# A change to a kernel

A Trainium2 kernel in raw Bass. Each change is traced through the code before it is run; then its result is given, and at the end why.

## The inputs

From the reference program:

~~~python
kernel_name = 'mk_seq_preln_d1_jaxref_r4_021d00'
~~~

The reference program's inputs, by name, type and shape:

~~~text
L0_attn_x: float32 [4, 2048, 256]
L0_attn_w_qkv: float32 [768, 256]
L0_attn_b_qkv: float32 [768]
L0_attn_w_o: float32 [256, 256]
L0_attn_b_o: float32 [256]
L0_ffn_w_gate: float32 [8, 256]
L0_ffn_w1: float32 [8, 256, 128]
L0_ffn_w2: float32 [8, 128, 256]
L0_ffn_w3: float32 [8, 256, 128]
L0_ffn_sw1: float32 [256, 256]
L0_ffn_sw2: float32 [256, 256]
L0_ffn_sw3: float32 [256, 256]
L0_ffn_expert_bias: float32 [8]
~~~

## The kernel

This version passes the check below. Parts that the changes do not touch are left out, as marked.

~~~python
from contextlib import ExitStack, nullcontext
import concourse.bass as bass
from concourse import mybir
F32, BF16, I32 = mybir.dt.float32, mybir.dt.bfloat16, mybir.dt.int32
ALU, ACT, AX = mybir.AluOpType, mybir.ActivationFunctionType, mybir.AxisListType
ds = bass.ds
B, L, D, H = 4, 2048, 256, 16
C = D // H
P = 128
TOK = B * L
TILES = TOK // P
GT = 4
GN = GT * P
GROUPS = TOK // GN
GPB = L // GN
DH = D // P
KT = L // P
HEADS = B * H
HPH = P // C
HID, NE, NG = 128, 8, 4
# ... lines 21 to 26 left out
NORM_UP = 1.02
def bcast(ap, pos, n):
    ap = ap.unsqueeze(pos)
    shape = list(ap.shape)
    shape[pos] = n
    return ap.broadcast_to(shape)
def wait_apart(eng, count, value, mark):
    eng.wait_ge(count, value)
    eng.sem_inc(mark, 1)
def flat(ap):
    return ap.rearrange("p a d -> p (a d)")
def qkv_stage(nc, sb, sem, ps, m):
# ... lines 39 to 45 stand in the diff
        vst = sb(ctx, "vst", [P, 2, H, GT, C], F32)
# ... lines 47 to 54 stand in the diff
        bn, aggr, veps_ready, rstd_ready, xln_ready = (sem("a_bn"), sem("a_aggr"), sem("a_veps_ready"), sem("a_rstd_ready"),
# ... lines 56 to 70 stand in the diff
            def load_x(b):
                for c in range(GPB):
                    sp.dma_start(m.x[:, ds((b * GPB + c) * GT, GT), :], m.xg[ds(b * GPB + c, 1)].rearrange("o p t d -> p (o t) d")).then_inc(x_ld, 16)
            def store_qk(b):
                for c in range(GPB):
                    for j in range(4):
                        wait_apart(sp, split_ready, b * (GPB * 4) + (c * 4 + j + 3), mark)
# ... lines 78 to 84 stand in the diff
                    sp.dma_start(m.v_dram[:, ds(b * H, H), c * GT * C:(c + 1) * GT * C],
                                 vst[:, c % 2, :, :, :].rearrange("p h t c -> p h (t c)")).then_inc(stored[c % 2], 16)
            load_x(0)
            with sp.Fori(0, B - 1) as b:
                wait_apart(sp, x_ld, b * (16 * GPB) + 16 * GPB, mark)
                load_x(b + 1)
                store_qk(b)
            store_qk(B - 1)
            for u in range(2):
                sp.wait_ge(stored[u], 96 * (GROUPS // 2 + 1))
            sp.wait_ge(fin, 4)
            for b in range(B):
                sp.dma_start(m.kmax_dram[b * H:(b + 1) * H, :].rearrange("(j h) n -> h j n", j=2), krow[:, :, :]).then_inc(k_stored, 16)
            sp.wait_ge(k_stored, 16 * B)
        @block.gpsimd
        def _(pool):
            def norm(g, c):
                wait_apart(pool, aggr, g + 1, mark)
                nc.gpsimd.tensor_scalar(veps[:, :], mv[:, c % 2, :, 1], EPS, None, ALU.add).then_inc(veps_ready, 1)
                pool.wait_ge(veps_ready, g + 1)
                nc.gpsimd.tensor_tensor(m.rstd1[:, ds(g * GT, GT)], veps[:, :], m.mhalf[:, 0:GT], ALU.pow).then_inc(rstd_ready, 1)
# ... lines 106 to 117 stand in the diff
                    g = b * GPB + c
                    if not (last and c == GPB - 1):
                        norm(g + 1, (c + 1) % GPB)
                    project(g, b, c)
# ... lines 122 to 133 stand in the diff
                    last = nc.vector.bn_stats(st6[:, c % 2, t, :], flat(m.x[:, ds(g * GT + t, 1), :]))
                last.then_inc(bn, 1)
                wait_apart(dve, bn, g + 1, mark)
                for t in range(GT):
                    last = nc.vector.bn_aggr(mv[:, c % 2, t, :], st6[:, c % 2, t, :])
# ... lines 139 to 186 stand in the diff
            dve.wait_ge(fin, 4)
# ... lines 188 to 255 stand in the diff
def attention_stage(nc, sb_of, sem_of, ps, m, exact):
    run = "_exact" if exact else ""
    def sem(name):
        return sem_of(name + run)
    def sb(ctx, name, shape, dt):
        return sb_of(ctx, name + run, shape, dt)
    def when_needed(eng):
# ... lines 263 to 267 left out
    STEPS = 4 * KT
    slot = [s % 3 for s in range(STEPS - 1)] + [1]
    back_to = [next(d for d in range(1, STEPS) if slot[(s - d) % STEPS] == slot[s]) for s in range(STEPS)]
    with ExitStack() as ctx:
# ... lines 272 to 274 left out
        vst = sb(ctx, "vst_b", [P, 2, KT * C], F32)
# ... lines 276 to 286 left out
        setup, mark = sem("b_setup"), sem("b_mark")
# ... lines 288 to 296 left out
        else:
            kept, fin, worst_turned = sem("b_kept"), sem("b_fin"), sem("b_worst_turned")
# ... lines 299 to 302 left out
        block = ctx.enter_context(nc.Block())
        @block.sync
        def _(sp):
            def load(n, u):
                row = 0
                for s, times in Q_GROUPS:
                    src = m.scr[0][s, ds(n * C, C), :]
                    sp.dma_start(qs[u][row:row + times * C, :], bcast(src, 0, times) if times > 1 else src).then_inc(qk_ld[u], 16)
                    row += times * C
                row = 0
                for s, parts in K_RUNS:
                    sp.dma_start(ks[u][row:row + parts * C, :], m.scr[1][s:s + parts, ds(n * C, C), :]).then_inc(qk_ld[u], 16)
                    row += parts * C
                sp.dma_start(vst[:, u, :], m.v_dram[:, ds(n, 1), :].rearrange("p o c -> p (o c)")).then_inc(v_ld[u], 16)
                if not exact:
                    sp.dma_start(qs[u][SR:SR + 1, :], m.qn_dram[ds(n, 1), :]).then_inc(qk_ld[u], 16)
                    sp.dma_start(ks[u][SR:SR + 1, :], m.kmax_dram[ds(n, 1), :]).then_inc(qk_ld[u], 16)
            def put_shift(n, u):
                if exact:
                    wait_apart(sp, shift_ready, n + 1, mark)
                    for a in range(2):
                        sp.dma_start(qs[u][SR + a:SR + a + 1, :], shift[:, u, a, :]).then_inc(shift_ld[u], 16)
            def store(n, u):
                wait_apart(sp, hd_done, n + 1, mark)
                for j in range(4):
                    sp.dma_start(m.heads_dram[ds(n * C, C), j * 512:(j + 1) * 512],
                                 hout[32 * j + C:32 * (j + 1), u, :]).then_inc(hd_stored[u], 16)
            def turn(i, first):
                for u in range(2):
                    put_shift(2 * i + (u - 2), u)
                    wait_apart(sp, sc_done, i * STEPS + (u - 1) * 2 * KT, mark)
                    load(2 * i + u, u)
                    if not (first and u == 0):
                        store(2 * i + (u - 3), 1 - u)
# ... lines 337 to 352 left out
        def _(pool):
            def stage_v(i, u):
                wait_apart(pool, v_ld[u], i * 16 + 16, mark)
                nc.gpsimd.tensor_copy(vs[:, u, :, C:2 * C], vst[:, u, :].rearrange("p (t c) -> p t c", c=C)).then_inc(v_staged, 1)
            with when_needed(pool):
                nc.gpsimd.memset(vs[:, :, :, 0:C], 1.0).then_inc(setup, 1)
                for u in range(2):
                    stage_v(0, u)
                with pool.Fori(1, PAIRS) as i:
                    for u in range(2):
                        wait_apart(pool, pv_done, i * (2 * KT) + (u - 1) * KT + PS, mark)
                        stage_v(i, u)
        @block.vector
        def _(dve):
# ... lines 367 to 393 left out
            def pair(i, last):
                for u in range(2):
                    n = 2 * i + u
                    if exact and not (last and u == 1):
                        row_max(n + 1, i + u, 1 - u)
                    finish(n, i, u)
            with when_needed(dve):
                for count, free in ((pv_done, PS), (o_evac, 2), (hd_stored[0], 64), (hd_stored[1], 64)):
                    dve.sem_inc(count, free)
                if exact:
                    for u in range(2):
                        nc.vector.memset(ks[u][SR:stack, :], 1.0).then_inc(setup, 1)
                    for count, free in ((mx_red, 1), (shift_ld[0], 32), (shift_ld[1], 32)):
                        dve.sem_inc(count, free)
# ... lines 408 to 412 left out
            if not exact:
                dve.wait_ge(kept, HEADS)
                nc.vector.reduce_max(worst[:, :], rcmax[:, :], AX.X).then_inc(fin, 1)
                dve.wait_ge(worst_turned, 1)
                nc.vector.reduce_max(verdict[:, 0:1], sc[0][0:1, 0, 0:P], AX.X).then_inc(fin, 1)
                dve.wait_ge(fin, 2)
                nc.vector.tensor_scalar(verdict[:, 1:2], verdict[:, 0:1], 1.0 / LEAST_SUM, None, ALU.is_le).then_inc(fin, 1)
                dve.wait_ge(fin, 3)
                nc.vector.tensor_scalar(m.flag[:, :], verdict[:, 1:2], -1.0, 1.0, ALU.mult, ALU.add).then_inc(fin, 1)
                dve.wait_ge(fin, 4)
        @block.scalar
        def _(act):
            with when_needed(act):
                with act.Fori(0, PAIRS) as i:
                    for s in range(STEPS):
                        if s % 2 == 0:
                            act.wait_ge(pv_done, i * (2 * KT) + s // 2 + 1)
                        act.wait_ge(sc_done, i * STEPS + s + 1)
                        half = s % 2
                        nc.scalar.activation(probs[:, s // 2 % PS, half * (L // 2):(half + 1) * (L // 2)], sc[slot[s]],
                                             ACT.Exp, scale=SCALE).then_inc(exp_done, 1)
        @block.tensor
        def _(pe):
            def max_scores(n, i, u):
# ... lines 437 to 444 left out
                nc.tensor.transpose(ob[u][0:KT, 0:P], rowmax[:, :], m.ident[:, :]).then_inc(rowT, 1)
                pe.wait_ge(shift_ld[u], i * 32 + 64)
                pe.wait_ge(shift_ready, n + 1)
            def scores(i, s, first):
                i, s, first = (i, s, first) if s < STEPS else (i + 1, s - STEPS, False)
                u, kt, half = s // (2 * KT), s // 2 % KT, s % 2
# ... lines 451 to 471 left out
            def pair(i, first, last):
                for t in range(2 * KT):
                    for s in (2 * t + 3, 2 * t + 4):
                        if not (last and s >= STEPS):
                            scores(i, s, first)
                    values(i, t // KT, t % KT)
            with when_needed(pe):
# ... lines 479 to 482 left out
                with pe.Fori(1, PAIRS - 1) as i:
                    pair(i, False, False)
                pair(PAIRS - 1, False, True)
            if not exact:
                pe.wait_ge(fin, 1)
                nc.tensor.transpose(sc[0][0:1, 0, 0:P], worst[:, :], m.ident[:, :]).then_inc(worst_turned, 1)
def dense_stage(nc, sb, sem, ps, m):
    with ExitStack() as ctx:
        hT = sb(ctx, "hT", [P, 2, DH, GN], F32)
# ... lines 492 to 498 stand in the diff
        th = sb(ctx, "th", [P, DH, GN], F32)
        gT = sb(ctx, "gT", [P, DH, GN], F32)
        y = sb(ctx, "y", [P, 2, GT, D], F32)
        hT_ld0, hT_ld1, xb_ready, ln1_ready, t1_ready = sem("c_hT_ld0"), sem("c_hT_ld1"), sem("c_xb_ready"), sem("c_ln1_ready"), sem("c_t1_ready")
        pj_done, x1_ready = sem("c_pj_done"), sem("c_x1_ready")
        bn, aggr, veps_ready, rstd_ready, xf_ready = (sem("c_bn"), sem("c_aggr"), sem("c_veps_ready"), sem("c_rstd_ready"),
                                                      sem("c_xf_ready"))
        ftr_done, fT_ready, lg_done, lg_evac = sem("c_ftr_done"), sem("c_fT_ready"), sem("c_lg_done"), sem("c_lg_evac")
        ab_done, th_ready, sg_ready, g_ready = sem("c_ab_done"), sem("c_th_ready"), sem("c_sg_ready"), sem("c_g_ready")
# ... lines 508 to 529 stand in the diff
            def load_heads(b, c):
                sp.dma_start(hT[:, c % 2, :, :], m.heads_dram[ds(b * D, D), c * GN:(c + 1) * GN]
                             .rearrange("(k p) n -> p k n", p=P)).then_inc(hT_ld[c % 2], 16)
            def store_out(g, u):
                wait_apart(sp, y_ready, g + 2, mark)
                sp.dma_start(m.og[ds(g, 1)].rearrange("o p t d -> p (o t) d"), y[:, u, :, :]).then_inc(stored, 16)
                wait_apart(sp, stored, g * 16 + 48, mark)
            def batch(b, last):
                for c in range(GPB):
                    if not (last and c >= GPB - 2):
                        wait_apart(sp, pj_done, b * GPB + (c + 2), mark)
                        load_heads(b + (c + 2) // GPB, (c + 2) % GPB)
                    store_out(b * GPB + c, c % 2)
            load_heads(0, 0)
            load_heads(0, 1)
            with sp.Fori(0, B - 1) as b:
                batch(b, False)
# ... lines 547 to 554 stand in the diff
                    g = b * GPB + c
                    pool.wait_ge(x1_ready, g + 1)
                    nc.gpsimd.tensor_tensor(xb[:, :, :], m.x[:, ds(g * GT, GT), :], bcast(m.bo[:, :], 1, GT), ALU.add).then_inc(xb_ready, 1)
                    wait_apart(pool, aggr, g + 1, mark)
                    nc.gpsimd.tensor_scalar(veps[:, :], mv[:, c % 2, :, 1], EPS, None, ALU.add).then_inc(veps_ready, 1)
                    pool.wait_ge(veps_ready, g + 1)
                    nc.gpsimd.tensor_tensor(m.rstd2[:, ds(g * GT, GT)], veps[:, :], m.mhalf[:, 0:GT], ALU.pow).then_inc(rstd_ready, 1)
# ... lines 562 to 574 stand in the diff
            with act.Fori(0, GROUPS) as g:
                feed(g, None)
        @block.vector
        def _(dve):
            nc.vector.tensor_scalar(m.sw2h[:, :, :], m.sw2[:, :, :], 0.5, None, ALU.mult).then_inc(half_ready, 1)
            def join(g, u):
                for t in range(GT):
                    last = nc.vector.tensor_scalar(t1[:, t, :], flat(m.x[:, ds(g * GT + t, 1), :]),
# ... lines 583 to 586 left out
                nc.vector.tensor_tensor(t1[:, :, :], t1[:, :, :], xb[:, :, :], ALU.add).then_inc(t1_ready, 1)
                dve.wait_ge(t1_ready, g + 1)
                dve.wait_ge(pj_done, g + 2)
                nc.vector.tensor_tensor(m.x[:, ds(g * GT, GT), :], t1[:, :, :], pj, ALU.add).then_inc(x1_ready, 1)
                wait_apart(dve, x1_ready, g + 2, mark)
                for t in range(GT):
                    last = nc.vector.bn_stats(st6[:, t, :], flat(m.x[:, ds(g * GT + t, 1), :]))
                last.then_inc(bn, 1)
                wait_apart(dve, bn, g + 1, mark)
                for t in range(GT):
                    last = nc.vector.bn_aggr(mv[:, u, t, :], st6[:, t, :])
                last.then_inc(aggr, 1)
                dve.wait_ge(aggr, g + 1)
                nc.vector.tensor_copy(m.stat2[:, ds(g * GT, GT), :], mv[:, u, :, :]).then_inc(kept, 1)
# ... lines 601 to 610 stand in the diff
                                                   op0=ALU.add, op1=ALU.mult).then_inc(sg_ready, 1)
                    dve.wait_ge(sg_ready, g * DH + k + 1)
                    if k == 0:
# ... lines 614 to 641 stand in the diff
                            last = nc.tensor.matmul(ab[h][:, o, :], w[:, k, h * P:(h + 1) * P], fT[:, k, :], start=(k == 0), stop=(k == DH - 1))
                    last.then_inc(ab_done, 1)
                pe.wait_ge(y_ready, g + 1)
                for t in range(GT):
# ... lines 646 to 658 stand in the diff
    QT = 2
    STEPS = TILES // QT
    BIG = 3.0e38
    with ExitStack() as ctx:
        w1 = sb(ctx, "w1", [P, DH, NE, HID], F32)
        w3 = sb(ctx, "w3", [P, DH, NE, HID], F32)
        w2 = sb(ctx, "w2", [P, NE, D], F32)
# ... lines 666 to 668 left out
        rest = RT * JE * 3 // 2
# ... lines 670 to 703 left out
        ab = ps[0:NE, 0:2, :]
# ... lines 705 to 711 left out
        block = ctx.enter_context(nc.Block())
        @block.sync
        def _(sp):
            for dst, src in ((w1, m.w1_dram), (w3, m.w3_dram)):
                for k in range(DH):
                    sp.dma_start(dst[:, k, :, :], src[:, k * P:(k + 1) * P, :].rearrange("e p h -> p e h")).then_inc(w_ld, 16)
            sp.dma_start(w2[:, :, :], m.w2_dram.rearrange("e p d -> p e d")).then_inc(w_ld, 16)
            sp.dma_start(rows[:, :], m.out_rows).then_inc(rows_ld, 16)
            sp.wait_ge(arow_ready, 1)
            for u in range(2):
                sp.dma_start(a2[u * JE:(u + 1) * JE, :], arow[:, :].rearrange("j (e h) -> j e h", h=HID)).then_inc(a_ld, 16)
            sp.wait_ge(final_ready, 1)
            sp.dma_start(m.out_rows, final[:, :]).then_inc(out_st, 16)
            sp.wait_ge(out_st, 16)
        @block.gpsimd
        def _(pool):
            nc.gpsimd.memset(ad[:, :, :], 0.0).then_inc(tabs_ready, 1)
            pool.wait_ge(ohw_ready, 1)
            quarter = RT // 4
            for i in range(4):
                s = slice(i * quarter, (i + 1) * quarter)
                nc.gpsimd.tensor_tensor(ohw[:, s, :, :], bcast(ohkw[:, :, :, :].rearrange("p t k e -> p (t k) e")[:, s, :], 3, NE),
                                        bcast(span[:, s, :], 2, NE), ALU.mult).then_inc(ohw_ready, 1)
        @block.scalar
        def _(act):
            act.wait_ge(shifted, 1)
            nc.scalar.activation(s8[0][:, :, :], s8[0][:, :, :], ACT.Exp).then_inc(exped, 1)
            with act.Fori(0, STEPS // 2) as i:
                for u in range(2):
                    q = 2 * i + u
                    act.wait_ge(oh_tr, q + 1)
                    act.wait_ge(a_done, q + 1)
                    nc.scalar.copy(ohT[:, u, :, :].rearrange("p t n -> p (t n)"), trb[u][:, 0:QT * P]).then_inc(ohT_ready, 1)
                    act.wait_ge(z_ready, q + 1)
                    act.wait_ge(sil_ready, q + 1)
                    nc.scalar.activation(th[:, u, :, :], z[:, u, :, :], ACT.Tanh, scale=0.5).then_inc(th_ready, 1)
        @block.vector
        def _(dve):
            for count, free in ((a_done, 2), (sil_ready, 2), (sum_done, 2), (z_ready, 0), (ohT_ready, 2)):
                if free:
                    dve.sem_inc(count, free)
# ... lines 753 to 759 left out
            lg = m.logits[:, :, :]
# ... lines 761 to 769 left out
            biased = s8[2]
# ... lines 771 to 824 left out
            with dve.Fori(0, STEPS // 2) as i:
                for u in range(2):
                    q = 2 * i + u
                    dve.wait_ge(a_done, q + 3)
                    V.tensor_tensor(z[:, u, :, :], ab2[u].rearrange("p (r h) -> p r h", h=HID),
                                    bcast(m.flatwk(wk, q), 2, HID), ALU.mult).then_inc(z_ready, 1)
                    dve.wait_ge(th_ready, q + 1)
                    dve.wait_ge(sum_done, q + 1)
                    V.scalar_tensor_tensor(out=sil[:, u, :, :], in0=th[:, u, :, :], scalar=1.0, in1=z[:, u, :, :],
                                           op0=ALU.add, op1=ALU.mult).then_inc(sil_ready, 1)
            dve.wait_ge(g_done, 1)
            V.tensor_tensor(hT[:, :, :], gb.rearrange("p j e -> p e j"), bT[:, :, :], ALU.mult).then_inc(h_ready, 1)
            dve.wait_ge(rows_ld, 16)
            dve.wait_ge(o_done, 1)
            V.tensor_tensor(final[:, :], rows[:, :], ob, ALU.add).then_inc(final_ready, 1)
        @block.tensor
        def _(pe):
# ... lines 842 to 896 left out
def preln_attention_moe(nc, x, w_qkvT, b_qk, b_v, w_oT, b_o, w_gateT, w1, w2, w3, sw1T, sw2T, sw3T, expert_bias,
                        ident, headsum, iota, upto, rowno, out):
    m = Memory()
    with ExitStack() as outer:
        def sb(ctx, name, shape, dt):
            return ctx.enter_context(nc.sbuf_tensor(name, shape, dt))
        def sem(name):
            return outer.enter_context(nc.semaphore(name))
        outer_sb = lambda name, shape, dt: sb(outer, name, shape, dt)
        ps = outer.enter_context(nc.psum_tensor("ps", [P, 8, 512], F32))
# ... lines 907 to 912 left out
        m.wqkv = outer_sb("wqkv", [P, DH, 3 * D], F32)
# ... lines 914 to 916 left out
        m.sw2h = m.wqkv[:, :, 0:D]
        m.sw3 = outer_sb("sw3", [P, DH, D], F32)
        m.wg = outer_sb("wg", [P, DH, NE], F32)
        m.bqk = outer_sb("bqk", [P, 4], F32)
        m.bv = outer_sb("bv", [P, D], F32)
        m.bo = outer_sb("bo", [P, D], F32)
        m.ebias = outer_sb("ebias", [P, NE], F32)
        m.ident = outer_sb("ident", [P, P], F32)
        m.identb = outer_sb("identb", [P, P], BF16)
        headsum_f = outer_sb("headsum_f", [P, HPH], F32)
        m.headsum = outer_sb("headsum", [P, HPH], BF16)
# ... lines 928 to 933 stand in the diff
        m.flag = outer_sb("flag", [1, 1], I32)
        m.scr = [nc.dram_tensor(f"{n}_parts", [3, B * D, L], BF16, kind="Internal").ap() for n in ("q", "k")]
        m.qn_dram = nc.dram_tensor("q_norms", [B * H, L], BF16, kind="Internal").ap()
        m.kmax_dram = nc.dram_tensor("k_largest", [B * H, L], BF16, kind="Internal").ap()
        m.v_dram = nc.dram_tensor("v", [P, B * H, KT * C], F32, kind="Internal").ap()
        m.heads_dram = nc.dram_tensor("heads", [B * D, L], F32, kind="Internal").ap()
# ... lines 940 to 958 left out
        with nc.Block() as block:
            @block.sync
            def _(sp):
                for dst, src in m.loads:
                    sp.dma_start(dst, src).then_inc(w_ld, 16)
            @block.vector
            def _(dve):
# ... lines 966 to 971 stand in the diff
                dve.wait_ge(fill, 1)
        qkv_stage(nc, sb, sem, ps, m)
        attention_stage(nc, sb, sem, ps, m, exact=False)
        attention_stage(nc, sb, sem, ps, m, exact=True)
        dense_stage(nc, sb, sem, ps, m)
        routed_stage(nc, sb, sem, ps, m)
def kernel(**inputs):
# ... lines 979 to 983 left out
    turned = lambda name: np.ascontiguousarray(whole[name].T)
# ... lines 985 to 1004 left out
~~~

## The check

Each version is built for the chip and then run in the instruction-level simulator with its race detector on. The run must end, and the outputs must be finite and agree with the reference within bounds. A version can fail by a data race, a semaphore race, a deadlock, NaN or inf, wrong values, a read of memory that it has not written, or a refusal by the build. The simulator fills memory that was never written with NaN and refuses most reads of bytes that still belong to an earlier tile. The race detector takes semaphore waits and drains, with what follows from them, as order. Queue order serves between TensorE's matmuls and transposes, except in the row-tile case below; on another engine it does not order a compute instruction's write after an earlier compute instruction's read, whatever the distance. It also counts as data races, when nothing orders them, two engines on one PSUM bank and 32-partition quadrant, reads included; two matmuls from different row tiles of one tiling mode into one bank and quadrant; and two Pool instructions in which different Q7 cores both read or both write the same 16 partitions, the cores being counted from each operand's start partition. A wait on an engine's compute instruction covers its earlier compute instructions. Most reads of SBUF or PSUM bytes last written under another tensor's name are refused, padding included.

## Change 1, to the kernel above

~~~diff
--- before.py
+++ after.py
@@ -39,7 +39,7 @@
     with ExitStack() as ctx:
         xln = sb(ctx, "xln", [P, 2, GT, D], F32)
         xT = sb(ctx, "xT", [P, 2, DH, GN], F32)
-        r = sb(ctx, "r", [P, 2, GN], F32)
+        r = sb(ctx, "r", [P, 4, GN], F32)
         r1 = sb(ctx, "r1", [P, 2, GN], F32)
         split = sb(ctx, "split", [P, 2, 4, 3, GN], BF16)
         sq = sb(ctx, "sq", [P, 4, GN], BF16)
@@ -47,8 +47,10 @@
         st6 = sb(ctx, "st6", [P, 2, GT, 6], F32)
         mv = sb(ctx, "mv", [P, 2, GT, 2], F32)
         veps = sb(ctx, "veps", [P, GT], F32)
+        q2 = sb(ctx, "q2", [HPH, 2, GN], F32)
         qn = sb(ctx, "qn", [HPH, 2, 2, GN], BF16)
         nmax = sb(ctx, "nmax", [HPH, 2, GROUPS], F32)
+        kmax2 = sb(ctx, "kmax2", [HPH, 2], F32)
         kmax = sb(ctx, "kmax", [HPH, 2], F32)
         krow = xln[0:HPH, :, :, :].rearrange("h u t d -> h (u t d)").bitcast(BF16)[:, 0:2 * L].rearrange("h (a n) -> h a n", a=2)
         x_ld, kept, mark = sem("a_x_ld"), sem("a_kept"), sem("a_mark")
@@ -56,15 +58,16 @@
                                                        sem("a_xln_ready"))
         tr_done, xT_ready, qk_done, v_done, v_evac = (sem("a_tr_done"), sem("a_xT_ready"), sem("a_qk_done"), sem("a_v_done"),
                                                       sem("a_v_evac"))
-        r_ready, hi_ready, r1_ready, mid_ready, split_ready = (sem("a_r_ready"), sem("a_hi_ready"), sem("a_r1_ready"),
-                                                               sem("a_mid_ready"), sem("a_split_ready"))
+        r_ready, r1_ready, mid_ready, split_ready = sem("a_r_ready"), sem("a_r1_ready"), sem("a_mid_ready"), sem("a_split_ready")
+        q2_ready, qn_ready = sem("a_q2_ready"), sem("a_qn_ready")
         stored = [sem("a_stored0"), sem("a_stored1")]
         sq_ready, nrm_done, nrm_red = sem("a_sq_ready"), sem("a_nrm_done"), sem("a_nrm_red")
         fin, k_stored = sem("a_fin"), sem("a_k_stored")
+        kmax_red = sem("a_kmax_red")
         tr = ps[:, 0:2, :]
         qkb = ps[:, 2:4, :]
         vb = ps[:, 4:6, :].rearrange("p a (t d) -> p a t d", t=2)
-        nb = ps[0:HPH, 6, :]
+        nb = [ps[0:HPH, 6, :], ps[0:HPH, 7, :]]
         block = ctx.enter_context(nc.Block())
         @block.sync
         def _(sp):
@@ -78,7 +81,7 @@
                         sp.dma_start(m.scr[j // 2][:, ds(b * D + (j % 2) * P, P), c * GN:(c + 1) * GN]
                                      .rearrange("s p n -> p s n"),
                                      split[:, c % 2, j, :, :]).then_inc(stored[c % 2], 16)
-                    wait_apart(sp, nrm_red, b * (4 * GPB) + (4 * c + 3), mark)
+                    wait_apart(sp, qn_ready, b * (2 * GPB) + (2 * c + 4), mark)
                     sp.dma_start(m.qn_dram[ds(b * H, H), c * GN:(c + 1) * GN].rearrange("(j h) n -> h j n", j=2),
                                  qn[:, c % 2, :, :]).then_inc(stored[c % 2], 16)
                     wait_apart(sp, v_evac, b * GPB + (c + 2), mark)
@@ -106,12 +109,15 @@
             def project(g, b, c):
                 for j in range(4):
                     n = g * 4 + j
-                    pool.wait_ge(r1_ready, n + 3)
+                    pool.wait_ge(r1_ready, n + 5)
                     wait_apart(pool, stored[c % 2], b * 192 + 96 * (c // 2 + 1), mark)
                     nc.gpsimd.tensor_copy(split[:, c % 2, j, 1, :], r1[:, j % 2, :]).then_inc(mid_ready, 1)
                     pool.wait_ge(mid_ready, n + 1)
                     nc.gpsimd.tensor_tensor(split[:, c % 2, j, 2, :], r1[:, j % 2, :], split[:, c % 2, j, 1, :],
                                             ALU.subtract).then_inc(split_ready, 1)
+                for j in range(2):
+                    pool.wait_ge(q2_ready, g * 2 + j + 1)
+                    nc.gpsimd.tensor_tensor(qn[:, c % 2, j, :], q2[:, j, :], bcast(m.half[0:HPH, 0], 1, GN), ALU.pow).then_inc(qn_ready, 1)
             norm(0, 0)
             def batch(b, last):
                 for c in range(GPB):
@@ -122,12 +128,14 @@
             with pool.Fori(0, B - 1) as b:
                 batch(b, False)
             batch(B - 1, True)
+            pool.wait_ge(fin, 2)
+            nc.gpsimd.tensor_tensor(kmax[:, :], kmax2[:, :], bcast(m.half[0:HPH, 0], 1, 2), ALU.pow).then_inc(fin, 1)
         @block.vector
         def _(dve):
-            for count, free in ((r_ready, 2), (r1_ready, 2), (split_ready, 2), (xT_ready, 1), (v_done, 2), (v_evac, 1),
-                                (nrm_done, 4), (nrm_red, 1), (tr_done, 2), (stored[0], 96), (stored[1], 96)):
+            for count, free in ((r_ready, 4), (r1_ready, 4), (split_ready, 2), (xT_ready, 1), (v_done, 2), (v_evac, 1),
+                                (nrm_done, 4), (nrm_red, 2), (qn_ready, 2), (tr_done, 2), (stored[0], 96), (stored[1], 96)):
                 dve.sem_inc(count, free)
-            def norm(g, b, c):
+            def statistics(g, b, c):
                 if c == 0:
                     wait_apart(dve, x_ld, b * (16 * GPB) + 16 * GPB, mark)
                 for t in range(GT):
@@ -139,48 +147,56 @@
                 last.then_inc(aggr, 1)
                 dve.wait_ge(aggr, g + 1)
                 nc.vector.tensor_copy(m.stat1[:, ds(g * GT, GT), :], mv[:, c % 2, :, :]).then_inc(kept, 1)
+            def normalise(g, c):
                 dve.wait_ge(tr_done, g + 1)
                 dve.wait_ge(rstd_ready, g + 1)
                 for t in range(GT):
                     nc.vector.tensor_scalar(xln[:, c % 2, t, :], flat(m.x[:, ds(g * GT + t, 1), :]),
                                             mv[:, c % 2, t, 0:1], m.rstd1[:, ds(g * GT + t, 1)],
                                             ALU.subtract, ALU.mult).then_inc(xln_ready, 1)
-            def project(g, b, c):
-                dve.wait_ge(stored[c % 2], b * 192 + 96 * (c // 2 + 1))
+            def parts(g, c):
                 for j in range(4):
                     n = g * 4 + j
-                    dve.wait_ge(r_ready, n + 3)
-                    nc.vector.tensor_copy(split[:, c % 2, j, 0, :], r[:, j % 2, :]).then_inc(hi_ready, 1)
-                    dve.wait_ge(hi_ready, n + 1)
+                    dve.wait_ge(r_ready, n + 5)
                     dve.wait_ge(split_ready, n + 1)
-                    nc.vector.tensor_tensor(r1[:, j % 2, :], r[:, j % 2, :], split[:, c % 2, j, 0, :],
+                    nc.vector.tensor_tensor(r1[:, j % 2, :], r[:, j, :], split[:, c % 2, j, 0, :],
                                             ALU.subtract).then_inc(r1_ready, 1)
                     dve.wait_ge(nrm_done, n + 1)
                     nc.vector.tensor_tensor(sq[:, j, :], split[:, c % 2, j, 0, :], split[:, c % 2, j, 0, :],
                                             ALU.mult).then_inc(sq_ready, 1)
+            def rest(g, b, c):
                 dve.wait_ge(v_done, g + 3)
-                for a in range(2):
-                    for t in range(2):
-                        last = nc.vector.tensor_tensor(
-                            vst[:, c % 2, :, 2 * a + t, :],
-                            vb[:, a, t, :].rearrange("p (h c) -> p h c", c=C),
-                            m.bv[:, :].rearrange("p (h c) -> p h c", c=C), ALU.add)
-                last.then_inc(v_evac, 1)
-                for j in range(2, 4):
+                dve.wait_ge(stored[c % 2], b * 192 + 96 * (c // 2 + 1))
+                nc.vector.tensor_tensor(vst[:, c % 2, :, :, :], vb.rearrange("p a t (h c) -> p h (a t) c", c=C),
+                                        bcast(m.bv[:, :].rearrange("p (h c) -> p h c", c=C), 2, GT), ALU.add).then_inc(v_evac, 1)
+                for j in range(4):
                     dve.wait_ge(nrm_done, g * 4 + j + 5)
-                    nc.vector.reduce_max(nmax[:, j - 2, ds(g, 1)], nb, AX.X).then_inc(nrm_red, 1)
-            norm(0, 0, 0)
+                    if j < 2:
+                        dve.wait_ge(qn_ready, g * 2 + j + 1)
+                        nc.vector.tensor_scalar(q2[:, j, :], nb[j % 2], NORM_UP, None, ALU.mult).then_inc(nrm_red, 1)
+                        dve.wait_ge(nrm_red, g * 4 + j + 3)
+                        dve.sem_inc(q2_ready, 1)
+                    else:
+                        nc.vector.reduce_max(nmax[:, j - 2, ds(g, 1)], nb[j % 2], AX.X).then_inc(nrm_red, 1)
+            statistics(0, 0, 0)
+            normalise(0, 0)
             def batch(b, last):
                 for c in range(GPB):
                     g = b * GPB + c
-                    if not (last and c == GPB - 1):
-                        norm(g + 1, b + (c + 1) // GPB, (c + 1) % GPB)
-                    project(g, b, c)
+                    more = not (last and c == GPB - 1)
+                    if more:
+                        statistics(g + 1, b + (c + 1) // GPB, (c + 1) % GPB)
+                    parts(g, c)
+                    if more:
+                        normalise(g + 1, (c + 1) % GPB)
+                    rest(g, b, c)
             with dve.Fori(0, B - 1) as b:
                 batch(b, False)
             batch(B - 1, True)
-            dve.wait_ge(nrm_red, GROUPS * 4 + 1)
-            nc.vector.reduce_max(kmax[:, :], nmax[:, :, :], AX.X).then_inc(fin, 1)
+            dve.wait_ge(nrm_red, GROUPS * 4 + 2)
+            nc.vector.reduce_max(kmax[:, :], nmax[:, :, :], AX.X).then_inc(kmax_red, 1)
+            dve.wait_ge(kmax_red, 1)
+            nc.vector.tensor_scalar(kmax2[:, :], kmax[:, :], NORM_UP, None, ALU.mult).then_inc(fin, 1)
             nc.vector.memset(krow[:, :, :], -1.0).then_inc(fin, 1)
             dve.wait_ge(fin, 3)
             nc.vector.tensor_tensor(krow[:, :, :], krow[:, :, :], bcast(kmax[:, :], 2, L), ALU.mult).then_inc(fin, 1)
@@ -188,68 +204,67 @@
             dve.wait_ge(kept, GROUPS)
         @block.scalar
         def _(act):
-            def norm(g, c):
+            def turned(g, c):
                 act.wait_ge(tr_done, g + 3)
                 act.wait_ge(v_done, g + 1)
                 nc.scalar.copy(xT[:, c % 2, 0, :], tr[:, 0, :])
                 nc.scalar.copy(xT[:, c % 2, 1, :], tr[:, 1, :]).then_inc(xT_ready, 1)
-            def project(g, b, c):
+            def biased(g, b, c):
+                act.wait_ge(stored[c % 2], b * 192 + 96 * (c // 2 + 1))
                 for j in range(4):
                     n = g * 4 + j
                     act.wait_ge(qk_done, n + 1)
                     act.wait_ge(r1_ready, n + 1)
-                    nc.scalar.activation(r[:, j % 2, :], qkb[:, j % 2, :], ACT.Identity,
-                                         bias=m.bqk[:, j:j + 1]).then_inc(r_ready, 1)
-                act.wait_ge(stored[c % 2], b * 192 + 96 * (c // 2 + 1))
-                for j in range(2):
-                    act.wait_ge(nrm_done, g * 4 + j + 5)
-                    nc.scalar.activation(qn[:, c % 2, j, :], nb, ACT.Sqrt, scale=NORM_UP).then_inc(nrm_red, 1)
+                    nc.scalar.activation(split[:, c % 2, j, 0, :], qkb[:, j % 2, :], ACT.Identity, bias=m.bqk[:, j:j + 1])
+                    nc.scalar.activation(r[:, j, :], qkb[:, j % 2, :], ACT.Identity, bias=m.bqk[:, j:j + 1]).then_inc(r_ready, 1)
+            turned(0, 0)
+            def batch(b, last):
+                for c in range(GPB):
+                    g = b * GPB + c
+                    biased(g, b, c)
+                    if not (last and c == GPB - 1):
+                        turned(g + 1, (c + 1) % GPB)
+            with act.Fori(0, B - 1) as b:
+                batch(b, False)
+            batch(B - 1, True)
+        @block.tensor
+        def _(pe):
+            def norm(g, c):
+                pe.wait_ge(xT_ready, g + 1)
+                for t in range(GT):
+                    pe.wait_ge(xln_ready, g * GT + t + 1)
+                    for k in range(DH):
+                        last = nc.tensor.transpose(tr[:, k, t * P:(t + 1) * P], xln[:, c % 2, t, k * P:(k + 1) * P], m.ident[:, :])
+                last.then_inc(tr_done, 1)
+            def qk(g, c):
+                pe.wait_ge(xT_ready, g + 2)
+                for j in range(4):
+                    pe.wait_ge(r_ready, g * 4 + j + 3)
+                    for k in range(DH):
+                        last = nc.tensor.matmul(qkb[:, j % 2, :], m.wqkv[:, k, j * P:(j + 1) * P], xT[:, c % 2, k, :],
+                                                start=(k == 0), stop=(k == DH - 1))
+                    last.then_inc(qk_done, 1)
+            def v(g, c):
+                pe.wait_ge(v_evac, g + 1)
+                for t in range(GT):
+                    for k in range(DH):
+                        last = nc.tensor.matmul(vb[:, t // 2, t % 2, :], xT[:, c % 2, k, t * P:(t + 1) * P],
+                                                m.wqkv[:, k, 2 * D:3 * D], start=(k == 0), stop=(k == DH - 1))
+                last.then_inc(v_done, 1)
+            def norms(g):
+                for j in range(4):
+                    pe.wait_ge(sq_ready, g * 4 + j + 1)
+                    pe.wait_ge(nrm_red, g * 4 + j + 1)
+                    nc.tensor.matmul(nb[j % 2], m.headsum[:, :], sq[:, j, :], start=True, stop=True).then_inc(nrm_done, 1)
             norm(0, 0)
             def batch(b, last):
                 for c in range(GPB):
                     g = b * GPB + c
+                    qk(g, c)
+                    v(g, c)
                     if not (last and c == GPB - 1):
                         norm(g + 1, (c + 1) % GPB)
-                    project(g, b, c)
-            with act.Fori(0, B - 1) as b:
-                batch(b, False)
-            batch(B - 1, True)
-            act.wait_ge(fin, 2)
-            nc.scalar.activation(kmax[:, :], kmax[:, :], ACT.Sqrt, scale=NORM_UP).then_inc(fin, 1)
-        @block.tensor
-        def _(pe):
-            def norm(g, c):
-                pe.wait_ge(xT_ready, g + 1)
-                for t in range(GT):
-                    pe.wait_ge(xln_ready, g * GT + t + 1)
-                    for k in range(DH):
-                        last = nc.tensor.transpose(tr[:, k, t * P:(t + 1) * P], xln[:, c % 2, t, k * P:(k + 1) * P], m.ident[:, :])
-                last.then_inc(tr_done, 1)
-            def project(g, c):
-                pe.wait_ge(xT_ready, g + 2)
-                for j in range(4):
-                    pe.wait_ge(r_ready, g * 4 + j + 1)
-                    for k in range(DH):
-                        last = nc.tensor.matmul(qkb[:, j % 2, :], m.wqkv[:, k, j * P:(j + 1) * P], xT[:, c % 2, k, :],
-                                                start=(k == 0), stop=(k == DH - 1))
-                    last.then_inc(qk_done, 1)
-                pe.wait_ge(v_evac, g + 1)
-                for t in range(GT):
-                    for k in range(DH):
-                        last = nc.tensor.matmul(vb[:, t // 2, t % 2, :], xT[:, c % 2, k, t * P:(t + 1) * P],
-                                                m.wqkv[:, k, 2 * D:3 * D], start=(k == 0), stop=(k == DH - 1))
-                last.then_inc(v_done, 1)
-                for j in range(4):
-                    pe.wait_ge(sq_ready, g * 4 + j + 1)
-                    pe.wait_ge(nrm_red, g * 4 + j + 1)
-                    nc.tensor.matmul(nb, m.headsum[:, :], sq[:, j, :], start=True, stop=True).then_inc(nrm_done, 1)
-            norm(0, 0)
-            def batch(b, last):
-                for c in range(GPB):
-                    g = b * GPB + c
-                    if not (last and c == GPB - 1):
-                        norm(g + 1, (c + 1) % GPB)
-                    project(g, c)
+                    norms(g)
             with pe.Fori(0, B - 1) as b:
                 batch(b, False)
             batch(B - 1, True)
@@ -492,7 +507,7 @@
         fT = sb(ctx, "fT", [P, DH, GN], F32)
         xb = sb(ctx, "xb", [P, GT, D], F32)
         t1 = sb(ctx, "t1", [P, GT, D], F32)
-        xf = sb(ctx, "xf", [P, 2, GT, D], F32)
+        xf = sb(ctx, "xf", [P, GT, D], F32)
         st6 = sb(ctx, "st6c", [P, GT, 6], F32)
         mv = sb(ctx, "mvc", [P, 2, GT, 2], F32)
         veps = sb(ctx, "vepsc", [P, GT], F32)
@@ -508,22 +523,12 @@
         so_done, y_ready, stored = sem("c_so_done"), sem("c_y_ready"), sem("c_stored")
         hT_ld = [hT_ld0, hT_ld1]
         half_ready, kept, mark = sem("c_half_ready"), sem("c_kept"), sem("c_mark")
+        pj = ps[:, 0:2, :].rearrange("p a (t d) -> p (a t) d", t=2)
         tr = ps[:, 0:2, :]
-        pj = ps[:, 2:4, :].rearrange("p a (t d) -> p (a t) d", t=2)
-        so = ps[:, 4:6, :].rearrange("p a (t d) -> p (a t) d", t=2)
-        lg = ps[:, 4, 0:GT * NE].rearrange("p (t e) -> p t e", e=NE)
-        ab = [ps[:, 6:8, :], ps[:, 0:2, :]]
+        so = ps[:, 2:4, :].rearrange("p a (t d) -> p (a t) d", t=2)
+        lg = ps[:, 2, 0:GT * NE].rearrange("p (t e) -> p t e", e=NE)
+        ab = [ps[:, 4:6, :], ps[:, 6:8, :]]
         block = ctx.enter_context(nc.Block())
-        def pipeline(eng, join, feed):
-            join(0, 0)
-            with eng.Fori(0, GROUPS // 2 - 1) as i:
-                for u in range(2):
-                    join(2 * i + (u + 1), 1 - u)
-                    feed(2 * i + u, u)
-            g = GROUPS - 2
-            join(g + 1, 1)
-            feed(g, 0)
-            feed(g + 1, 1)
         @block.sync
         def _(sp):
             sp.sem_inc(stored, 32)
@@ -547,8 +552,8 @@
             batch(B - 1, True)
         @block.gpsimd
         def _(pool):
-            for count, free in ((pj_done, 1), (x1_ready, 1), (ftr_done, 2), (fT_ready, 1),
-                                (lg_evac, 1), (g_ready, 2), (so_done, 1), (y_ready, 1)):
+            for count, free in ((pj_done, 1), (x1_ready, 1), (ftr_done, 1), (fT_ready, 1), (lg_evac, 1), (g_ready, 1),
+                                (so_done, 1), (y_ready, 1)):
                 pool.sem_inc(count, free)
             with pool.Fori(0, B) as b:
                 for c in range(GPB):
@@ -562,13 +567,13 @@
         @block.scalar
         def _(act):
             def feed(g, u):
-                act.wait_ge(ftr_done, g + 3)
+                act.wait_ge(ftr_done, g + 2)
                 nc.scalar.copy(fT[:, 0, :], tr[:, 0, :])
                 nc.scalar.copy(fT[:, 1, :], tr[:, 1, :]).then_inc(fT_ready, 1)
                 for k in range(DH):
                     act.wait_ge(ab_done, g * DH + k + 1)
                     if k == 0:
-                        act.wait_ge(g_ready, g + 2)
+                        act.wait_ge(g_ready, g + 1)
                     nc.scalar.activation(th[:, k, :], ab[k][:, 0, :], ACT.Tanh, scale=0.5).then_inc(th_ready, 1)
                 act.wait_ge(lg_done, g + 1)
                 nc.scalar.copy(m.logits[:, ds(g * GT, GT), :], lg).then_inc(lg_evac, 1)
@@ -601,10 +606,10 @@
                 dve.wait_ge(rstd_ready, g + 1)
                 dve.wait_ge(ftr_done, g + 1)
                 for t in range(GT):
-                    last = nc.vector.tensor_scalar(xf[:, u, t, :], flat(m.x[:, ds(g * GT + t, 1), :]),
+                    last = nc.vector.tensor_scalar(xf[:, t, :], flat(m.x[:, ds(g * GT + t, 1), :]),
                                                    mv[:, u, t, 0:1], m.rstd2[:, ds(g * GT + t, 1)], ALU.subtract, ALU.mult)
                 last.then_inc(xf_ready, 1)
-            def feed(g, u):
+            def gate(g):
                 for k in range(DH):
                     dve.wait_ge(th_ready, g * DH + k + 1)
                     nc.vector.scalar_tensor_tensor(out=th[:, k, :], in0=th[:, k, :], scalar=1.0, in1=ab[k][:, 0, :],
@@ -614,28 +619,51 @@
                         dve.wait_ge(so_done, g + 1)
                     last = nc.vector.tensor_tensor(gT[:, k, :], th[:, k, :], ab[k][:, 1, :], ALU.mult)
                 last.then_inc(g_ready, 1)
+            def put_out(g, u):
                 dve.wait_ge(so_done, g + 2)
                 dve.wait_ge(stored, g * 16 + 16)
                 nc.vector.tensor_tensor(y[:, u, :, :], m.x[:, ds(g * GT, GT), :], so, ALU.add).then_inc(y_ready, 1)
-            pipeline(dve, join, feed)
+            def pair(i, first, last):
+                for u in range(2):
+                    g = 2 * i + u
+                    if not (first and u == 0):
+                        put_out(2 * i + (u - 1), 1 - u)
+                    if not (last and u == 1):
+                        join(2 * i + (u + 1), 1 - u)
+                    gate(g)
+            join(0, 0)
+            pair(0, True, False)
+            with dve.Fori(1, GROUPS // 2 - 1) as i:
+                pair(i, False, False)
+            pair(GROUPS // 2 - 1, False, True)
+            put_out(GROUPS - 1, 1)
         @block.tensor
         def _(pe):
             pe.wait_ge(half_ready, 1)
-            def join(g, u):
+            def project(g, u):
                 pe.wait_ge(hT_ld[u], (g - u) * 8 + 16)
-                pe.wait_ge(x1_ready, g + 1)
+                pe.wait_ge(fT_ready, g + 1)
                 for t in range(GT):
                     for k in range(DH):
                         last = nc.tensor.matmul(pj[:, t, :], hT[:, u, k, t * P:(t + 1) * P], m.wo[:, k, :], start=(k == 0), stop=(k == DH - 1))
                 last.then_inc(pj_done, 1)
-            def feed(g, u):
+            def turn(g):
+                pe.wait_ge(x1_ready, g + 2)
                 pe.wait_ge(xf_ready, g + 1)
+                for t in range(GT):
+                    for k in range(DH):
+                        last = nc.tensor.transpose(tr[:, k, t * P:(t + 1) * P], xf[:, t, k * P:(k + 1) * P], m.ident[:, :])
+                last.then_inc(ftr_done, 1)
+            def add_shared(g):
+                pe.wait_ge(lg_evac, g + 2)
                 pe.wait_ge(g_ready, g + 2)
                 for t in range(GT):
                     for k in range(DH):
-                        last = nc.tensor.transpose(tr[:, k, t * P:(t + 1) * P], xf[:, u, t, k * P:(k + 1) * P], m.ident[:, :])
-                last.then_inc(ftr_done, 1)
+                        last = nc.tensor.matmul(so[:, t, :], gT[:, k, t * P:(t + 1) * P], m.sw2h[:, k, :], start=(k == 0), stop=(k == DH - 1))
+                last.then_inc(so_done, 1)
+            def widen(g):
                 pe.wait_ge(fT_ready, g + 2)
+                pe.wait_ge(g_ready, g + 1)
                 for h in range(DH):
                     for o, w in ((0, m.sw1), (1, m.sw3)):
                         for k in range(DH):
@@ -646,13 +674,21 @@
                     for k in range(DH):
                         last = nc.tensor.matmul(lg[:, t, :], fT[:, k, t * P:(t + 1) * P], m.wg[:, k, :], start=(k == 0), stop=(k == DH - 1))
                 last.then_inc(lg_done, 1)
-                pe.wait_ge(lg_evac, g + 2)
-                pe.wait_ge(g_ready, g + 3)
-                for t in range(GT):
-                    for k in range(DH):
-                        last = nc.tensor.matmul(so[:, t, :], gT[:, k, t * P:(t + 1) * P], m.sw2h[:, k, :], start=(k == 0), stop=(k == DH - 1))
-                last.then_inc(so_done, 1)
-            pipeline(pe, join, feed)
+            def pair(i, first, last):
+                for u in range(2):
+                    g = 2 * i + u
+                    turn(g)
+                    if not (first and u == 0):
+                        add_shared(2 * i + (u - 1))
+                    if not (last and u == 1):
+                        project(2 * i + (u + 1), 1 - u)
+                    widen(g)
+            project(0, 0)
+            pair(0, True, False)
+            with pe.Fori(1, GROUPS // 2 - 1) as i:
+                pair(i, False, False)
+            pair(GROUPS // 2 - 1, False, True)
+            add_shared(GROUPS - 1)
 def routed_stage(nc, sb, sem, ps, m):
     RT = 2 * TILES
     JE = NE * NE
@@ -928,6 +964,7 @@
         m.ones = outer_sb("ones", [P, P], F32)
         m.zeros = outer_sb("zeros", [P, P], F32)
         m.mhalf = outer_sb("mhalf", [P, GT], F32)
+        m.half = outer_sb("half", [P, 1], F32)
         m.iota = outer_sb("iota", [P, NE], F32)
         m.upto = outer_sb("upto", [P, NE, NE], F32)
         m.rowno = outer_sb("rowno", [P, 2 * TILES], F32)
@@ -966,6 +1003,7 @@
                 nc.vector.memset(m.ones[:, :], 1.0)
                 nc.vector.memset(m.zeros[:, :], 0.0)
                 nc.vector.memset(m.mhalf[:, :], -0.5)
+                nc.vector.memset(m.half[:, :], 0.5)
                 dve.wait_ge(w_ld, 16 * len(m.loads))
                 nc.vector.tensor_copy(m.headsum[:, :], headsum_f[:, :])
                 nc.vector.tensor_copy(m.identb[:, :], m.ident[:, :]).then_inc(fill, 1)
~~~

### Trace

1. The diff, hunk by hunk.
   - qkv buffers: `r` goes from 2 to 4 slots; new `q2`, `kmax2`; `hi_ready` goes; new `q2_ready`, `qn_ready`, `kmax_red`; `nb` becomes banks 6 and 7.
   - SP: the q-norm store waits `qn_ready`.
   - Pool: `project` waits `r1_ready` n+5, then makes `qn` by pow; the tail makes `kmax` by pow.
   - DVE: primes change; `norm` splits into `statistics` and `normalise`, `project` into `parts` and `rest`; `vst` becomes one instruction.
   - ACT: writes `split[...,0,:]` and `r`; both Sqrt uses go.
   - PE: `project` splits into `qk`, `v`, `norms`, with `norm(g+1)` between.
   - dense: one `xf`; `pj`/`tr` on banks 0-1, `so`/`lg` on 2-3, `ab` on 4-7; primes fall to 1; new loop order on DVE and PE.
   - Outer: `m.half`, filled with 0.5.

2. `r` and the high part. Here n = 4g+j and GPB = 4. `r_ready` is primed 4; DVE's wait n+5 means ACT entry n is done. The high-part activation has no increment, but the following `r` activation on ACT does, and a wait on it covers the earlier one. ACT's `act.wait_ge(r1_ready, n + 1)`, primed 4, means subtracts through n-4 are done, the last readers of `r[:, j, :]`. PE's `g * 4 + j + 3` means ACT entries through n-2 are done, so `qkb[:, j % 2]` is free. For n=0, 3 ≤ 4; for n=63, 66 leaves 62 done, through 61.

3. Can ACT overwrite `split[c%2,j,0]` while `sq` of group g-2 still reads it? The stored count proves only q norms, not j=2,3. The `r1_ready` wait stands before the write, however: at group g, j=0 it needs the subtract of entry 4(g-1), which follows all `sq` instructions of group g-2 on DVE. That wait closes it. The DMA reads close with `stored`: each group adds 4×16+16+16 = 96, primed 96, and two groups per parity make 192 a batch.

4. `r1` and Pool: DVE waits `split_ready` n+1, primed 2, so Pool's n-2 is finished and `r1[:, j % 2]` is free. Pool's n+5 on `r1_ready` is subtract n done. SP's n+3 on `split_ready` is Pool's n done, which implies ACT's high part through DVE.

5. Norms. `nrm_red` is primed 2; PE's wait 4g+j+1 means entries through n-2 are evacuated, so `nb[j % 2]` is free. DVE's `nrm_done` wait n+5, primed 4, means matmul n is done. `sq` waits n+1, so matmul n-4 has read that slot. In the norms DVE and PE are on different banks otherwise. `dve.wait_ge(nrm_red, g * 4 + j + 3)` is the completion of the `q2` write, and only then does `dve.sem_inc(q2_ready, 1)` issue. Does `q2[:, j]` get overwritten before Pool reads it? `qn_ready` is primed 2 and DVE waits 2g+j+1, thus pow of (g-1, j) is done. SP's `2 * c + 4` over 8b is 2g+4: both pows done; the last is 34 = 2+32.

6. Operand legality. The pow takes `q2` in SBUF, partitions 0-7, and `m.half[0:HPH, 0]` spread by step 0; no PSUM reaches Pool, which the Trainium skill forbids on its PSUM page. All Pool operands start at partition 0, so cores do not cross. `m.half` is filled before `fill` rises, and DVE waits for it before the block ends. The `vst` add reads `vb` as h step 16, (a t) step 256, c step 1: a's step 512 equals 2×256, so the merge is exact. That is three free dimensions, matching the three 3-D patterns of `s3s3d3_tt`. Only one tensor input is PSUM. The index a·2+t matches the old `2 * a + t`.

7. Deadlock in qkv. DVE runs statistics(g+1), parts(g), normalise(g+1), rest(g). PE runs qk(g), v(g), norm(g+1), norms(g). Pool runs norm(g+1), project(g), pows(g). parts(g) needs ACT's biased(g) from qk(g), and Pool's project(g), which needs statistics(g+1) before it. normalise(g+1) has its rstd. Norms(g) feeds rest(g), and rest(g) feeds the pows. v(g+1) waits for rest(g)'s evacuation, which precedes its norm waits. ACT's turned(g+1) needs norm(g+1), ahead of norms(g). `stored` waits reach back two groups. No cycle.

8. Same-engine writes after reads. `mv[c%2]` is read by normalise(g) and rewritten by bn_aggr of g+2; the `bn` wait between covers every earlier DVE instruction. `veps` on Pool is rewritten after `aggr` of g+1, which DVE issues after normalise(g) waited `rstd_ready`. `st6` is covered by the `aggr` wait. `xln` slots are covered by `tr_done` g+1.

9. Tail. `kmax` is reduced, waited by `kmax_red`; `kmax2` makes `fin` 1, the memset 2, Pool's pow 3, the final multiply 4. Pool's overwrite of `kmax` waits 2, after DVE's read. `krow` aliases `xln`; the last transposes precede norms(15) on PE, which DVE waited for. `GROUPS * 4 + 2` = 66 matches.

10. Dense banks 0-1, `pj` and `tr` by turns. project(g) waits `fT_ready` g+1, primed 1: ACT has copied tr(g-1). turn(g) waits `x1_ready` g+2: DVE has added pj(g), and `xf_ready` g+1. join(g) waits `ftr_done` g+1, so turn(g-1) has read the single `xf`. ACT overwrites `fT` after `ftr_done` g+2; widen(g-1) precedes that turn on PE. All close.

11. Banks 2-3, `lg` and `so`. add_shared(g) waits `lg_evac` g+2, so lg(g) has been copied. widen(g) keeps `pe.wait_ge(y_ready, g + 1)` ahead of the lg matmuls, so put_out(g-1) has finished with `so`; bank 3 is covered too, since add_shared(g) comes later. On 4-7, widen waits `g_ready` g+1: gate(g-1) done, and it followed ACT's tanh by `th_ready`. `th` has the same wait on ACT. `gT` is guarded by `so_done` g+1 in gate(g).

12. Order of the dense loops. At step g PE does turn(g), add_shared(g-1), project(g+1), widen(g); DVE does put_out(g-1), join(g+1), gate(g). add_shared(g-1) needs gate(g-1), from DVE's previous step. put_out needs that; join(g+1) needs project(g+1), which needs ACT's copy of tr(g); gate(g) needs widen(g). No cycle. Ends: g=0 skips put_out and add_shared, g=15 skips join(16), and `put_out(15,1)` and `add_shared(15)` follow. Fori covers i=1..6. SP's load of heads g+2 waits project(g), then store g needs put_out(g) at step g+1; project(g+3) at step g+2 finds its load.

13. Primes by Pool: PE's first project waits `fT_ready`, incremented after pj_done, x1_ready and ftr_done. `y_ready`, last, gates the lg path, and `g_ready` gates widen. No increment overtakes its prime. In qkv DVE alone increments `nrm_red`; Pool adds to `qn_ready` only after DVE's later `q2_ready`.

14. Values: (1.02·x)^0.5 equals the old Sqrt form, x being a sum of squares. Space grows by about 8 KiB in qkv and shrinks in dense; the total cannot be formed from the printed lines.

15. No fault is found. The riskiest access is ACT's write to `split[...,0,:]` over `sq`'s read, closed by `act.wait_ge(r1_ready, n + 1)`; next is bank sharing of `pj` and `tr`, closed by `fT_ready` g+1 and `x1_ready` g+2. The forecast is a pass.

Verdict before the run: it passes the check (chance of passing: 86 in 100).

### Result

The version passed the check.

## Why change 1 passed

A near version read memory that it had not written, or went out of bounds:

~~~text
RuntimeError: Attempt to read data for sbuf tensor qn (id: 45) accessed memory that's uninitialized
~~~

From that version to this one:

~~~diff
--- before.py
+++ after.py
@@ -82,5 +82,5 @@
                                      .rearrange("s p n -> p s n"),
                                      split[:, c % 2, j, :, :]).then_inc(stored[c % 2], 16)
-                    wait_apart(sp, qn_ready, b * (2 * GPB) + (2 * c + 2), mark)
+                    wait_apart(sp, qn_ready, b * (2 * GPB) + (2 * c + 4), mark)
                     sp.dma_start(m.qn_dram[ds(b * H, H), c * GN:(c + 1) * GN].rearrange("(j h) n -> h j n", j=2),
                                  qn[:, c % 2, :, :]).then_inc(stored[c % 2], 16)
@@ -117,5 +117,5 @@
                                             ALU.subtract).then_inc(split_ready, 1)
                 for j in range(2):
-                    pool.wait_ge(q2_ready, g * 2 + j + 3)
+                    pool.wait_ge(q2_ready, g * 2 + j + 1)
                     nc.gpsimd.tensor_tensor(qn[:, c % 2, j, :], q2[:, j, :], bcast(m.half[0:HPH, 0], 1, GN), ALU.pow).then_inc(qn_ready, 1)
             norm(0, 0)
@@ -134,5 +134,5 @@
         def _(dve):
             for count, free in ((r_ready, 4), (r1_ready, 4), (split_ready, 2), (xT_ready, 1), (v_done, 2), (v_evac, 1),
-                                (nrm_done, 4), (nrm_red, 2), (qn_ready, 2), (q2_ready, 2), (tr_done, 2), (stored[0], 96), (stored[1], 96)):
+                                (nrm_done, 4), (nrm_red, 2), (qn_ready, 2), (tr_done, 2), (stored[0], 96), (stored[1], 96)):
                 dve.sem_inc(count, free)
             def statistics(g, b, c):
~~~

`qn` is the likeliest place to break. Its writer moved from ACT to Pool, and SP stores it to `m.qn_dram`. DVE primes `qn_ready` with 2, and Pool adds one per pow, two per group. SP waits `b * (2 * GPB) + (2 * c + 4)`, which is 2g + 4: the prime plus both pows of every group through g. At g = 0 that is 4, and at g = 15 it is 34 = 2 + 32. `qn[:, c % 2, :, :]` is therefore complete when the store is issued.

The near version waited `(2 * c + 2)`. At g = 0 that is 2, which the prime alone meets. SP by then has seen only Pool's four subtracts, through `split_ready`, and Pool issues the pows later, so the store read unwritten `qn`. The message names that tensor; the store is the only printed reader.

Its other two differences cancel: `q2_ready` primed 2 and a wait of `g * 2 + j + 3` ask for the same number of real increments as no prime and `g * 2 + j + 1`. The rule, from the code's counts, is that a wait for data to be read must count the prime plus the producers' increments (a wait for a free slot may be met by the prime); the check refuses most unwritten reads.

On a chip. No chip run of this version is shown, and a pass in the simulator leaves that open.

The trace in hindsight. The forecast was right. Step 5 decided it: `2 * c + 4` is "2g+4: both pows done", last 34. Step 3 is false in "the stored count proves only q norms, not j=2,3". The full 96 also contains the v store, which SP issues after `v_evac` reaches g + 2; primed 1, that means `rest(g)` has evacuated, and DVE issues it after every `sq` of `parts(g)`. So `stored` closes that overwrite as well; the `r1_ready` argument also holds. The pass settles, for the build and the simulator, the space total that step 14 could not form and the operand layouts of step 6.

To carry over. When a buffer gets a new producer and a primed semaphore, check that the consumer's first wait exceeds the prime by all the increments of the group it reads, here 4 with a prime of 2.
